# A change to a kernel

A Trainium2 kernel in raw Bass. Each change is traced through the code before it is run; then its result is given, and at the end why.

## The inputs

From the reference program:

~~~python
kernel_name = 'mk_vit_tower_d1_tok_img768_r4_28b017'
~~~

The reference program's inputs, by name, type and shape:

~~~text
x: float32 [64, 3, 224, 224]
L0_tok_W: float32 [192, 768]
L0_tok_b: float32 [192]
L0_tok_class_token: float32 [1, 192]
L0_tok_pos_embed: float32 [197, 192]
L0_attn_w_q: float32 [8, 192, 96]
L0_attn_w_k: float32 [8, 192, 96]
L0_attn_w_v: float32 [8, 192, 96]
L0_attn_w_o: float32 [8, 96, 192]
L0_attn_rel_emb: float32 [8, 199, 96, 1]
L0_ffn_qkv_w: float32 [192, 2304]
L0_ffn_qkv_b: float32 [2304]
L0_ffn_q_norm_w: float32 [64]
L0_ffn_q_norm_b: float32 [64]
L0_ffn_k_norm_w: float32 [64]
L0_ffn_k_norm_b: float32 [64]
L0_ffn_wg_w: float32 [192, 10]
L0_ffn_wg0_w: float32 [192, 2]
L0_ffn_wg1_w: float32 [192, 2]
L0_ffn_proj_w: float32 [768, 192]
L0_ffn_proj_b: float32 [192]
~~~

## The kernel

This version passes the check below. Parts that the changes do not touch are left out, as marked.

~~~python
from contextlib import ExitStack
import concourse.bass as bass
from concourse import mybir
ALU = mybir.AluOpType
ACT = mybir.ActivationFunctionType
AX = mybir.AxisListType
F32 = mybir.dt.float32
F32R = mybir.dt.float32r
IMAGES, CHANNELS, SIDE = 64, 3, 224
GRID = 14
PATCH = SIDE // GRID
DIM = 192
PATCHES = GRID * GRID
SEQ = PATCHES + 1
AH, AD = 8, 96
FH, FD = 12, 64
SHARED = 2
ROUTED = FH - SHARED
TOPK = 2
MAX_DIST = 100
LN_EPS = 1e-5
FLT_EPS = 1.1920929e-07
TILES = 2
HALF = PATCHES // TILES
ROWS = HALF + 1
COLS = TILES * ROWS
KEYS = (ROWS, HALF)
TILE_AT = (slice(0, ROWS), slice(ROWS, COLS))
PW = PATCH // 2
TOK_K = CHANNELS * PATCH
QK_W = 2 * FH * FD
V_W = FH * FD
GATES_W = 2 + SHARED + ROUTED
W1_W = 3 * AH * AD
W2_W = QK_W + V_W + GATES_W
CHUNK = 512
VCHUNK = 384
HEADS = AH + FH
AG, FG = AH // 2, FH // 2
LAG = 3
FILL = {
# ... lines 42 to 44 left out
    15: [("v1", 0, 0)], 16: [("v1", 0, 1)], 17: [("v1", 1, 0)], 18: [("v1", 1, 1)], 19: [("qk2", 0, 0)],
}
EARLY = [("qk2", 0, 0)]
PREP = {s: ("qk1", s + 1) for s in range(AH - 1)}
PREP |= {AH - 1 + 2 * j: ("ft", j) for j in range(FG)}
PREP |= {10: ("x1t",), 16: ("x2t",), HEADS - 1: ("qk1", 0)}
BANK_ORDER = [u for s in range(HEADS) for u in FILL.get(s, []) + ([PREP[s]] if s in PREP else [])]
assert len(BANK_ORDER) % 2 == 0
BANK_USES = len(BANK_ORDER) // 2
BANK_USE = {name: n for n, name in enumerate(BANK_ORDER)}
V2_ORDER = [name[1:] for name in BANK_ORDER if name[0] == "v2"]
DVE_STEPS = 50
class Turn:
    def __init__(self, k, parity, half, att, ffn, tok, proj, before):
        self.k, self.p, self.half = k, parity, half
        self.att, self.ffn, self.tok, self.proj = att, ffn, tok, proj
        self.before = before
    def has(self, name):
        if name[0] in ("tok", "x1t", "v1") or name == ("qk1", 0):
            return self.tok
        if name[0] in ("qk1", "out", "x2t") or name in EARLY:
            return self.att
        return self.proj if name[0] == "proj" else self.ffn
    def head(self, g):
        if g < 0:
            return self.before.head(g + HEADS) if self.before else None
        return self.att if g < AH else self.ffn
def turns_before():
    t = Turn(-1, 1, 0, False, False, True, False, None)
    yield t
    t = Turn(0, 0, 0, True, False, True, False, t)
    yield t
    yield Turn(1, 1, 0, True, True, True, False, t)
def loop_turn(it, p):
    full = Turn(None, None, None, True, True, True, True, None)
    return Turn(it * 2 + (2 + p), p, it + 1, True, True, True, True, full)
LOOPS = (IMAGES - 4) // 2
def turns_after():
    t = Turn(None, None, None, True, True, True, True, None)
    for k in range(2 + 2 * LOOPS, IMAGES + 2):
        t = Turn(k, k % 2, k // 2, k < IMAGES, k <= IMAGES, k < IMAGES - 1, True, t)
        yield t
LAST_STEP = 12
def steps_of(t):
    last = isinstance(t.k, int) and t.k == IMAGES + 1
    return range(LAST_STEP + 1 if last else HEADS)
class Steps:
    def __init__(self, sem, base=0):
        self.sem, self.base, self.n = sem, base, 0
    def mark(self, ins):
        ins.then_inc(self.sem, 1)
        self.n += 1
    def value(self):
        return self.base + self.n
def vit_kernel(nc, x, tok_w, tok_b, cls, pos, w_q, w_k, w_v, w_o, rel_emb, qkv_w, qkv_b,
               qn_w, qn_b, kn_w, kn_b, wg, wg0, wg1, proj_w, proj_b, out):
    ext_w = 2 * (SEQ - 1) + 1
    dist_dram = nc.dram_tensor("dist_ext", (AH, SEQ, ext_w), F32, kind="Internal").ap()
    with ExitStack() as ctx:
        def sb(name, shape, dt=F32):
            return ctx.enter_context(nc.sbuf_tensor(name, shape, dt))
        def ps(name, shape):
            return ctx.enter_context(nc.psum_tensor(name, shape, F32))
        def sem(name):
            return ctx.enter_context(nc.semaphore(name))
        ident = sb("ident", [128, 128])
# ... lines 111 to 121 left out
        aff = sb("aff", [128, 4])
        ximg = sb("ximg", [2 * TOK_K, GRID, SIDE])
        h0 = [sb(f"h0_{p}", [ROWS, TILES, DIM]) for p in range(2)]
        h1 = sb("h1", [ROWS, TILES, DIM])
        h1b = [sb(f"h1b{p}", [ROWS, TILES, DIM]) for p in range(2)]
        osb = [sb(f"osb{p}", [ROWS, TILES, DIM]) for p in range(2)]
        xn = [sb(f"xn{n}", [ROWS, TILES, DIM + 64]) for n in (1, 2)]
        xh = [sb(f"xh{n}", [128, 2, COLS], F32R) for n in (1, 2)]
        xl = [sb(f"xl{n}", [128, COLS], F32R) for n in (1, 2)]
        values = sb("values", [128, 2, TILES * V_W])
        v1, v2 = (values[0:ROWS, n, :].rearrange("p (t e) -> p t e", t=TILES) for n in range(2))
        qkt = [sb(f"qkt{i}", [AD, 2, COLS]) for i in range(2)]
        logits = [sb(f"logits{i}", [ROWS, TILES, COLS]) for i in range(2)]
        prob = [sb(f"prob{i}", [ROWS, TILES, COLS]) for i in range(4)]
        negmax = [sb(f"negmax{i}", [ROWS, 2 * TILES]) for i in range(4)]
        psumr = [sb(f"rowsum{i}", [ROWS, TILES]) for i in range(4)]
# ... lines 138 to 143 left out
        sq_full = sb("sq", [128, QK_W])
        sq = sq_full[0:ROWS, :]
        ss = sb("ss", [ROWS, TILES, 2 * FH])
        qz = [[sb(f"qz{i}{a}", [128, COLS]) for a in range(2)] for i in range(2)]
        kt = [sb(f"kt{i}", [128, COLS]) for i in range(2)]
        bn = [sb(f"bn{n}", [ROWS, TILES, 6]) for n in (1, 2)]
        mv = [sb(f"mv{n}", [ROWS, TILES, 2]) for n in (1, 2)]
        var = [sb(f"var{n}", [ROWS, TILES]) for n in (1, 2)]
# ... lines 152 to 170 left out
        bank_s = [ps(f"bank_s{i}", [128, 512]) for i in range(2)]
# ... lines 172 to 195 left out
        s_var, s_rstd, s_xn, s_xhi, s_xlo = (
            [sem(f"s_{what}{n}") for n in (1, 2)] for what in ("var", "rstd", "xn", "xhi", "xlo"))
# ... lines 198 to 200 left out
        s_score = sem("s_score")
        s_logit = sem("s_logit")
        s_max = sem("s_max")
        s_exp = sem("s_exp")
        s_rec = sem("s_rec")
        s_prob = sem("s_prob")
        s_pt = sem("s_pt")
# ... lines 208 to 218 left out
        s_glog = sem("s_glog")
        s_gexp = sem("s_gexp")
        s_ft = sem("s_ft")
        s_fk = sem("s_fk")
        s_osb = sem("s_osb")
        s_out = [sem(f"s_out{p}") for p in range(2)]
        def ev(img, per_image, n):
            return img * per_image + n + 1
        def head_ev(t, g):
            return (t.k + 1) * HEADS + (g + 2)
        def pair_ev(t, u):
            return (t.k + 1) * (HEADS // 2) + (u + 2)
        def pass_over(eng, sem_, value):
            eng.wait_ge(sem_, value - 1)
            eng.sem_inc(sem_, 1)
        def q_bank(name):
            return bank_q[BANK_USE[name] % 2]
        def q_full(eng, t, name):
            n = BANK_USE[name]
            eng.wait_ge(s_q_full[n % 2], (t.k + 1) * BANK_USES + (n // 2 + 1))
        def q_wait_free(eng, t, name):
            n = BANK_USE[name]
            value = (t.k + 1) * BANK_USES + n // 2
            if not isinstance(value, int) or value > 0:
                eng.wait_ge(s_q_free[n % 2], value)
        def q_filled(ins, name):
            ins.then_inc(s_q_full[BANK_USE[name] % 2], 1)
        def q_free(eng, name, done, value):
            eng.wait_ge(done, value)
            eng.sem_inc(s_q_free[BANK_USE[name] % 2], 1)
        block = ctx.enter_context(nc.Block())
        x_rows = x.rearrange("n c (i r) w -> n c r i w", r=PATCH)
        N_MISC = 4 + 2 + 2 + 1 + 8 + 2 + AH + FG
        N_ZEROED = 3 + 7 + 4
        @block.sync
        def _(sp):
            def load_w1(dst_rows, src_rows):
                n = src_rows.stop - src_rows.start
                for k, w in enumerate((w_q, w_k, w_v)):
                    for dst, at in dst_rows:
                        o = dst[at:at + n, k * AH * AD:(k + 1) * AH * AD].rearrange("e (h d) -> e h d", h=AH)
                        sp.dma_start(o, w[:, src_rows, :].rearrange("h e d -> e h d")).then_inc(s_stage1, 16)
# ... lines 261 to 303 left out
            def load_x(img):
                for g in range(2):
                    for c in range(CHANNELS):
                        part = slice(g * TOK_K + c * PATCH, g * TOK_K + (c + 1) * PATCH)
                        w = SIDE - g * PW
                        src = x_rows[img, c, :, :, g * PW:SIDE] if isinstance(img, int) else \
                            x_rows[bass.ds(img, 1), c, :, :, g * PW:SIDE].rearrange("n r i w -> (n r) i w")
                        sp.dma_start(ximg[part, :, 0:w], src).then_inc(s_x, 16)
# ... lines 312 to 315 left out
            def turn(t):
                if t.proj:
                    img = t.k - 2
                    sp.wait_ge(s_osb, ev(img, TILES, 1) + 1)
                    at = (lambda a, b: out[img, a:b, :]) if isinstance(img, int) else \
                        (lambda a, b: out[bass.ds(img, 1), a:b, :].rearrange("n s e -> (n s) e"))
                    o = osb[t.p]
                    sp.dma_start(at(1, ROWS), o[0:HALF, 0, :]).then_inc(s_out[t.p], 16)
                    sp.dma_start(at(0, 1), o[HALF:ROWS, 0, :]).then_inc(s_out[t.p], 16)
                    sp.dma_start(at(ROWS, SEQ), o[0:HALF, 1, :]).then_inc(s_out[t.p], 16)
                if t.tok and not (isinstance(t.k, int) and t.k + 2 >= IMAGES):
                    q_full(sp, t, ("tok", 1))
                    load_x(t.k + 2)
# ... lines 329 to 338 left out
        def _(pe):
# ... lines 340 to 350 left out
            r1 = 2 * MAX_DIST - 1 - 128
            nc.tensor.transpose(bank_s[0][0:AH, 0:128], rel_sum[:, 0, :], ident[:, :]).then_inc(s_rel_t, 1)
            nc.tensor.transpose(bank_s[1][0:AH, 0:r1], rel_sum[0:r1, 1, :], ident[0:r1, 0:r1]).then_inc(s_rel_t, 1)
            def embed(bank, r):
                for w in range(PW):
                    cols = ximg[:, r * 7:(r + 1) * 7, :].rearrange("k i (j w) -> k i j w", w=PATCH)[:, :, :, w]
                    ins = nc.tensor.matmul(bank[0:HALF, 0:DIM], cols, wtok[:, w, :],
                                           start=(w == 0), stop=(w == PW - 1))
                return ins
            def transpose_x(bank, n):
                for t in range(TILES):
                    nc.tensor.transpose(bank[:, t * ROWS:(t + 1) * ROWS], xn[n][:, t, 0:128], ident[0:ROWS, 0:ROWS])
                    ins = nc.tensor.transpose(bank[:, COLS + t * ROWS:COLS + (t + 1) * ROWS],
                                              xn[n][:, t, 128:256], ident[0:ROWS, 0:ROWS])
                return ins
            def terms(n, w):
                hi_a, lo_a, hi_c, lo_c = w
                return [(xh[n][:, 0, :], lo_a), (xl[n][:, :], hi_a), (xh[n][:, 1, :], lo_c),
                        (xh[n][:, 1, :], hi_c), (xh[n][:, 0, :], hi_a)]
            def rows_by(bank_out, n, w, t, cols):
                tt = terms(n, w)
                for i, (a, b) in enumerate(tt):
                    ins = nc.tensor.matmul(bank_out, a[:, TILE_AT[t]], b[:, cols], start=(i == 0), stop=(i == len(tt) - 1))
                return ins
# ... lines 375 to 435 left out
            def fill_or_pass(t, name):
                if t.has(name):
                    fill(t, name)
                else:
                    q_wait_free(pe, t, name)
                    pe.sem_inc(s_q_full[BANK_USE[name] % 2], 1)
                    pe.sem_inc(s_q_free[BANK_USE[name] % 2], 1)
            def score(t, g):
                if not t.head(g):
                    return pass_over(pe, s_score, head_ev(t, g))
                if AH > g - 2 >= 0 and t.att:
                    pe.wait_ge(s_logit, ev(t.k, AH, g - 2))
                else:
                    pe.wait_ge(s_exp, head_ev(t, g - 2))
                if g < AH:
                    pe.wait_ge(s_qkt, ev(t.k, AH, g))
                    q, k = qkt[g % 2][:, 0, :], qkt[g % 2][:, 1, :]
                else:
                    j = (g - AH) // 2
                    pe.wait_ge(s_fk, ev(t.k - 1, FG, j))
                    q, k = qz[j % 2][g % 2], kt[j % 2][:, :]
                for r in range(TILES):
                    ins = nc.tensor.matmul(bank_s[g % 2][0:ROWS, r * COLS:(r + 1) * COLS], q[:, TILE_AT[r]], k,
                                           start=True, stop=True)
                ins.then_inc(s_score, 1)
            def transpose_p(t, g):
                if t.head(g) is None:
                    return None
                if not t.head(g):
                    return pass_over(pe, s_pt, head_ev(t, g))
                pe.wait_ge(s_prob, head_ev(t, g))
                pe.wait_ge(s_pte[g % 2], pair_ev(t, g // 2 - 1))
                for kt_ in range(TILES):
                    for r in range(TILES):
                        ins = nc.tensor.transpose(
                            bank_t[g % 2][0:ROWS, kt_ * COLS + r * ROWS:kt_ * COLS + (r + 1) * ROWS],
                            prob[g % 4][:, r, TILE_AT[kt_]], ident[0:ROWS, 0:ROWS])
                ins.then_inc(s_pt, 1)
            def mix(t, g):
                if t.head(g) is None:
                    return None
                if not t.head(g):
                    return pass_over(pe, s_pv, head_ev(t, g))
                pe.wait_ge(s_pte[g % 2], pair_ev(t, g // 2))
                u = g // 2
                if g % 2 == 0:
                    pe.wait_ge(s_ctx, pair_ev(t, u - 2))
                bank = bank_c[u % 2]
                gg = g % HEADS
                if gg < AH:
                    o, v = bank[0:AD, (g % 2) * COLS:(g % 2 + 1) * COLS], v1
                    cols = slice(gg * AD, (gg + 1) * AD)
                    if gg == 0:
                        pe.wait_ge(s_v1, ev(t.k, 4, 3))
                else:
                    f = gg - AH
                    o, v = bank[(f % 2) * 64:(f % 2) * 64 + 64, 0:COLS], v2
                    cols = slice(f * FD, (f + 1) * FD)
                    if f == 0:
                        pe.wait_ge(s_v2, ev(t.k - 1, 4, 3))
                for kt_ in range(TILES):
                    n = KEYS[kt_]
                    ins = nc.tensor.matmul(o, v[0:n, kt_, cols], probt[g % 2][0:n, kt_, :],
                                           start=(kt_ == 0), stop=(kt_ == 1))
                ins.then_inc(s_pv, 1)
            def turn(t):
                for s in steps_of(t):
                    for name in FILL.get(s, []):
                        fill_or_pass(t, name)
                    transpose_p(t, s - LAG)
                    mix(t, s - LAG - 1)
                    if s in PREP:
                        fill_or_pass(t, PREP[s])
                    score(t, s)
            for s in (s_score, s_pt, s_pv):
                pe.sem_inc(s, 1)
# ... lines 512 to 521 left out
        def _(act):
            def split_weights(tiles, first, n):
                for i, st in enumerate((stage_a, stage_c)):
                    act.wait_ge(s_staged, first + i + 1)
                    nc.scalar.activation(tiles[2 * i][:, :], st[:, 0:n], ACT.Copy).then_inc(s_whi, 1)
# ... lines 527 to 540 left out
            def split_hi(t, name, n):
                q_full(act, t, name)
                nc.scalar.activation(xh[n][:, :, :].rearrange("p a n -> p (a n)"), q_bank(name)[:, 0:2 * COLS],
                                     ACT.Copy).then_inc(s_xhi[n], 1)
            def qk_copy(t, h):
                name = ("qk1", h)
                img = t.k + 1 if h == 0 else t.k
                q_full(act, t, name)
                act.wait_ge(s_score, head_ev(t, h - 2 if h >= 2 else AH - 1 if h == 0 else -1))
                nc.scalar.activation(qkt[h % 2][:, :, :].rearrange("p a n -> p (a n)"),
                                     q_bank(name)[0:AD, 0:2 * COLS], ACT.Copy).then_inc(s_qkt, 1)
                q_free(act, name, s_qkt, ev(img, AH, h))
            def turned(t, j):
                name = ("ft", j)
                q_full(act, t, name)
                act.wait_ge(s_score, head_ev(t, AH + 2 * (j - 2) + 1 if j >= 2 else -1))
                bank = q_bank(name)
                for a in range(2):
                    r = slice(64 * a, 64 * a + 64)
                    ins = nc.scalar.activation(qz[j % 2][a][r, :], bank[r, 0:COLS], ACT.Identity,
                                               bias=aff[r, 1:2], scale=aff[r, 0:1])
                ins.then_inc(s_ft, 1)
            def exps(t, g):
                if not t.head(g):
                    return pass_over(act, s_exp, head_ev(t, g))
                act.wait_ge(s_max, head_ev(t, g))
                act.wait_ge(s_pt, head_ev(t, g - 4))
                for r in range(TILES):
                    a = logits[g % 2][:, r, 0:SEQ] if g < AH else bank_s[g % 2][0:ROWS, r * COLS:r * COLS + SEQ]
                    ins = nc.scalar.activation(prob[g % 4][:, r, 0:SEQ], a, ACT.Exp,
                                               bias=negmax[g % 4][:, r:r + 1],
                                               accum_out=psumr[g % 4][:, r:r + 1])
                ins.then_inc(s_exp, 1)
            def pt_copy(t, g):
                if g % 2 or t.head(g) is None:
                    return None
                if not t.head(g):
                    return pass_over(act, s_pte[0], pair_ev(t, g // 2))
                act.wait_ge(s_pt, head_ev(t, g))
                act.wait_ge(s_pv, head_ev(t, g - 2))
                nc.scalar.activation(probt[0][:, :, :].rearrange("p a n -> p (a n)"),
                                     bank_t[0][0:ROWS, 0:2 * COLS], ACT.Copy).then_inc(s_pte[0], 1)
            def ctx_copy(t, u):
                if t.head(2 * u) is None:
                    return None
                if not t.head(2 * u):
                    return pass_over(act, s_ctx, pair_ev(t, u))
                act.wait_ge(s_pv, head_ev(t, 2 * u + 1))
                uu = u % (HEADS // 2)
                if uu < AG:
                    nc.scalar.activation(ctx1[:, 2 * uu:2 * uu + 2, :].rearrange("p a n -> p (a n)"),
                                         bank_c[u % 2][0:AD, 0:2 * COLS], ACT.Copy).then_inc(s_ctx, 1)
                else:
                    nc.scalar.activation(ctx2[:, uu - AG, :], bank_c[u % 2][:, 0:COLS],
                                         ACT.Copy).then_inc(s_ctx, 1)
            def squares(t, r):
                act.wait_ge(s_qk2, ev(t.k - 1, 6, r * 3 + 2))
                if r == 1:
                    act.wait_ge(s_ss, ev(t.k - 1, TILES, 0))
                nc.scalar.activation(sq[:, :], qk2[:, r, :], ACT.Square).then_inc(s_sq, 1)
            def turn(t):
                for s in steps_of(t):
                    if s % 2 == 0:
                        ctx_copy(t, (s - LAG - 3) // 2)
                    pt_copy(t, s - LAG)
                    if s in PREP and t.has(PREP[s]):
                        name = PREP[s]
                        if name[0] == "qk1":
                            qk_copy(t, name[1])
                        elif name[0] == "ft":
                            turned(t, name[1])
                        else:
                            split_hi(t, name, 0 if name[0] == "x1t" else 1)
                    exps(t, s)
                    if t.ffn and s in (1, 3):
                        squares(t, s // 2)
                    if t.ffn and s == 6:
                        act.wait_ge(s_glog, t.k)
                        nc.scalar.activation(gexp[:, :, 0:GATES_W], glog[:, :, 0:GATES_W],
                                             ACT.Exp).then_inc(s_gexp, 1)
# ... lines 621 to 630 left out
        def _(dve):
            chain = Steps(s_dve)
            def step(ins):
                chain.mark(ins)
                return ins
            def ready(apart=False):
                dve.wait_ge(s_dve, chain.value())
                if apart:
                    dve.sem_inc(s_apart, 1)
# ... lines 640 to 664 left out
            def split_weights(tiles, first, n):
                for i, st in enumerate((stage_a, stage_c)):
                    dve.wait_ge(s_whi, first + i + 1)
                    for half in range(2):
                        cols = slice(half * (n // 2), (half + 1) * (n // 2))
                        nc.vector.tensor_tensor(tiles[2 * i + 1][:, cols], st[:, cols],
                                                tiles[2 * i][:, cols].bitcast(F32), ALU.subtract).then_inc(s_wlo, 1)
# ... lines 672 to 692 left out
            def statistics(h, n):
                for r in range(TILES):
                    step(nc.vector.bn_stats(bn[n][:, r, :], h[:, r, :]))
                ready(apart=True)
                for r in range(TILES):
                    step(nc.vector.bn_aggr(mv[n][:, r, :], bn[n][:, r, :]))
                ready()
                nc.vector.tensor_scalar(var[n][:, :], mv[n][:, :, 1], LN_EPS, None, ALU.add).then_inc(s_var[n], 1)
            def normalise(h, n, img):
                dve.wait_ge(s_rstd[n], img + 1)
                for r in range(TILES):
                    step(nc.vector.tensor_scalar(xn[n][:, r, 0:DIM], h[:, r, :], mv[n][:, r, 0:1],
                                                 rstd[n][:, r:r + 1], ALU.subtract, ALU.mult))
                ready()
                nc.vector.tensor_copy(xn[n][:, :, DIM:], xn[n][:, :, 128:DIM]).then_inc(s_xn[n], 1)
            def split_lo(t, name, n, img):
                dve.wait_ge(s_xhi[n], img + 1)
                bank = q_bank(name)
                step(nc.vector.tensor_tensor(xl[n][:, :], bank[:, 0:COLS], xh[n][:, 0, :].bitcast(F32), ALU.subtract))
                nc.vector.tensor_tensor(xh[n][64:128, 1, :], bank[64:128, COLS:2 * COLS],
                                        xh[n][64:128, 1, :].bitcast(F32), ALU.subtract).then_inc(s_xlo[n], 1)
                q_free(dve, name, s_xlo[n], img + 1)
            def by_tile(bank, rows, n):
                return bank[0:rows, 0:TILES * n].rearrange("p (t e) -> p t e", t=TILES)
            two = lambda a: a[:, :, 0:4].rearrange("p t (s n) -> p t s n", s=2)
# ... lines 718 to 737 left out
            def v_copy(t, name):
                _, r, c = name
                q_full(dve, t, name)
                if (r, c) == (0, 0):
                    dve.wait_ge(s_pv, head_ev(t, AH - 1))
                nc.vector.tensor_copy(v1[:, r, c * VCHUNK:(c + 1) * VCHUNK],
                                      q_bank(name)[0:ROWS, 0:VCHUNK]).then_inc(s_v1, 1)
                q_free(dve, name, s_v1, ev(t.k + 1, 4, r * 2 + c))
            def turned_keys(t, j):
                name = ("ft", j)
                dve.wait_ge(s_ft, ev(t.k - 1, FG, j))
                dve.wait_ge(s_score, head_ev(t, AH + 2 * (j - 2) + 1 if j >= 2 else -1))
                nc.vector.tensor_scalar(kt[j % 2][:, :], q_bank(name)[:, COLS:2 * COLS], aff[:, 2:3], aff[:, 3:4],
                                        ALU.mult, ALU.add).then_inc(s_fk, 1)
                q_free(dve, name, s_fk, ev(t.k - 1, FG, j))
            def variance(t, r):
                dve.wait_ge(s_sq, ev(t.k - 1, TILES, r))
                nc.vector.reduce_sum(ss[:, r, :], sq[:, :].rearrange("p (h d) -> p h d", d=FD),
                                     AX.X).then_inc(s_ss, 1)
                dve.wait_ge(s_ss, ev(t.k - 1, TILES, r))
                nc.vector.tensor_scalar(ss[:, r, :], ss[:, r, :], 1.0 / FD, LN_EPS, ALU.mult,
                                        ALU.add).then_inc(s_qvar, 1)
            def normalise_qk(t, r):
                dve.wait_ge(s_qrstd, ev(t.k - 1, TILES, r))
                view = qk2[:, r, :].rearrange("p (h d) -> p h d", d=FD)
                nc.vector.tensor_tensor(view, view, ss[:, r, :].unsqueeze(2).to_broadcast([ROWS, 2 * FH, FD]),
                                        ALU.mult).then_inc(s_qn, 1)
            def gate_logits(t):
                lg = glog
                step(nc.vector.tensor_reduce(gmax[:, :, 0:2], two(lg), AX.X, ALU.max))
                step(nc.vector.tensor_reduce(gmax[:, :, 2:3], lg[:, :, 4:14], AX.X, ALU.max))
                ready()
                step(nc.vector.tensor_tensor(two(lg), two(lg), b2(gmax), ALU.subtract))
                ready()
                nc.vector.tensor_tensor(lg[:, :, 4:14], lg[:, :, 4:14], b10(gmax[:, :, 2:3]),
                                        ALU.subtract).then_inc(s_glog, 1)
# ... lines 774 to 813 left out
            def maxes(t, g):
                if not t.head(g):
                    return pass_over(dve, s_max, head_ev(t, g))
                dve.wait_ge(s_score, head_ev(t, g))
                bank = bank_s[g % 2]
                nm = negmax[g % 4]
                if g < AH:
                    dve.wait_ge(s_exp, head_ev(t, g - 2))
                    dve.sem_inc(s_apart, 1)
                    for r in range(TILES):
                        ins = nc.vector.tensor_tensor_reduce(
                            logits[g % 2][:, r, 0:SEQ], bank[0:ROWS, r * COLS:r * COLS + SEQ],
                            dist[:, r, g, 0:SEQ], 1.0, -3.0e38, ALU.add, ALU.max, nm[:, 2 + r:3 + r])
                    ins.then_inc(s_logit, 1)
                    dve.wait_ge(s_logit, ev(t.k, AH, g))
                    nc.vector.tensor_scalar(nm[:, 0:TILES], nm[:, 2:4], -1.0, None, ALU.mult).then_inc(s_max, 1)
                else:
                    dve.wait_ge(s_exp, head_ev(t, g - 4))
                    nc.vector.tensor_reduce(nm[:, 0:TILES], bank[0:ROWS, 0:2 * COLS]
                                            .rearrange("p (t k) -> p t k", t=TILES)[:, :, 0:SEQ],
                                            AX.X, ALU.max, negate=True).then_inc(s_max, 1)
            def recip(t, g):
                if t.head(g) is None:
                    return None
                if not t.head(g):
                    return pass_over(dve, s_rec, head_ev(t, g))
                dve.wait_ge(s_exp, head_ev(t, g))
                dve.wait_ge(s_prob, head_ev(t, g - 4))
                if g % HEADS < AH:
                    nc.vector.reciprocal(rec[g % 4][:, :], psumr[g % 4][:, :]).then_inc(s_rec, 1)
                else:
                    step(nc.vector.reciprocal(psumr[g % 4][:, :], psumr[g % 4][:, :]))
                    ready()
                    nc.vector.tensor_tensor(rec[g % 4][:, :], psumr[g % 4][:, :], gate[:, :, g % HEADS - AH],
                                            ALU.mult).then_inc(s_rec, 1)
            def pt_copy(t, g):
                if g % 2 == 0 or t.head(g) is None:
                    return None
                if not t.head(g):
                    return pass_over(dve, s_pte[1], pair_ev(t, g // 2))
                dve.wait_ge(s_pt, head_ev(t, g))
                dve.wait_ge(s_pv, head_ev(t, g - 2))
                nc.vector.tensor_copy(probt[1][:, :, :].rearrange("p a n -> p (a n)"),
                                      bank_t[1][0:ROWS, 0:2 * COLS]).then_inc(s_pte[1], 1)
            def new_h(t, r):
                q_full(dve, t, ("tok", r))
                step(nc.vector.tensor_tensor(h0[1 - t.p][0:HALF, r, :], q_bank(("tok", r))[0:HALF, 0:DIM],
                                             posb[0:HALF, r, :], ALU.add))
                q_free(dve, ("tok", r), s_dve, chain.value())
                if r == 1:
                    statistics(h0[1 - t.p], 0)
            def attended(t, r):
                q_full(dve, t, ("out", r))
                if r == 0 and not (isinstance(t.k, int) and t.k == 0):
                    dve.wait_ge(s_h1b, t.k)
                nc.vector.tensor_tensor(h1[:, r, :], q_bank(("out", r))[0:ROWS, 0:DIM], h0[t.p][:, r, :],
                                        ALU.add).then_inc(s_h1, 1)
                q_free(dve, ("out", r), s_h1, ev(t.k, TILES, r))
                if r == 1:
                    statistics(h1, 1)
            def output(t, r):
                q_full(dve, t, ("proj", r))
                if r == 0:
                    dve.wait_ge(s_out[t.p], (t.half - 1) * 48 + 16)
                    dve.wait_ge(s_h1b, t.k - 1)
                nc.vector.tensor_tensor(osb[t.p][:, r, :], q_bank(("proj", r))[0:ROWS, 0:DIM], h1b[t.p][:, r, :],
                                        ALU.add).then_inc(s_osb, 1)
                q_free(dve, ("proj", r), s_osb, ev(t.k - 2, TILES, r) + 1)
            def turn(t):
                for s in steps_of(t):
                    for name in FILL.get(s, []):
                        if name[0] in ("qk2", "v2") and t.has(name):
                            add_bias(t, name)
                        if name[0] == "proj" and t.proj:
                            output(t, name[1])
                        if name[0] == "tok" and t.tok:
                            new_h(t, name[1])
                        if name[0] == "out" and t.att:
                            attended(t, name[1])
                        if name[0] == "v1" and t.tok:
                            v_copy(t, name)
                    if s == 9 and t.tok:
                        normalise(h0[1 - t.p], 0, t.k + 1)
                    if s == 15 and t.att:
                        normalise(h1, 1, t.k)
                    pt_copy(t, s - LAG)
                    recip(t, s - 1)
                    if s in PREP and t.has(PREP[s]):
                        name = PREP[s]
                        if name[0] == "x1t":
                            split_lo(t, name, 0, t.k + 1)
                        if name[0] == "x2t":
                            split_lo(t, name, 1, t.k)
                    maxes(t, s)
                    if t.ffn:
                        if s in PREP and PREP[s][0] == "ft":
                            turned_keys(t, PREP[s][1])
                        if s in (2, 4):
                            variance(t, s // 2 - 1)
                        if s in (5, 6):
                            normalise_qk(t, s - 5)
                        if s == 5:
                            gate_logits(t)
                        if s == 7:
                            gates_select(t)
                        if s == 8:
                            gates_scale(t)
# ... lines 921 to 934 left out
        def _(pool):
            nc.gpsimd.memset(ident[:, :], 0.0).then_inc(s_ident, 1)
            nc.gpsimd.memset(eps_pow[:, :], -0.5).then_inc(s_ident, 1)
            pool.wait_ge(s_ident, 2)
            nc.gpsimd.affine_select(out=ident[:, :], in_=ident[:, :], compare_op=ALU.not_equal, fill=1.0,
                                    base=0, pattern=[[-1, 128]], channel_multiplier=1).then_inc(s_ident, 1)
            zeros = [posb[96:ROWS, 1, :], h0[0][96:ROWS, 1, :], dist[:, 1, :, :]]
            zeros += [qz[i][a][64 * (1 - a):64 * (2 - a), :] for i in range(2) for a in range(2)]
            zeros += [pr[:, :, SEQ:COLS] for pr in prob]
            for n, z in enumerate(zeros):
                pool.wait_ge(s_ident, 3 + n)
                nc.gpsimd.memset(z, 0.0).then_inc(s_ident, 1)
            pool.wait_ge(s_ident, N_ZEROED)
            def rsqrt(ready, value, done, a, b, n):
                pool.wait_ge(ready, value)
                nc.gpsimd.tensor_tensor(b, a, eps_pow[0:ROWS, 0:n], ALU.pow).then_inc(done, 1)
            def scale(t, g):
                if t.head(g) is None:
                    return None
                if not t.head(g):
                    return pass_over(pool, s_prob, head_ev(t, g))
                pool.wait_ge(s_rec, head_ev(t, g))
                pr = prob[g % 4][:, :, 0:SEQ]
                nc.gpsimd.tensor_tensor(pr, pr, rec[g % 4][:, :].unsqueeze(2).to_broadcast([ROWS, TILES, SEQ]),
                                        ALU.mult).then_inc(s_prob, 1)
            def turn(t):
                for s in steps_of(t):
                    if s == 8 and t.tok:
                        rsqrt(s_var[0], t.k + 2, s_rstd[0], var[0][:, :], rstd[0][:, :], TILES)
                    if s == 14 and t.att:
                        rsqrt(s_var[1], t.k + 1, s_rstd[1], var[1][:, :], rstd[1][:, :], TILES)
                    scale(t, s - 1)
                    if s in (2, 4) and t.ffn:
                        r = s // 2 - 1
                        rsqrt(s_qvar, ev(t.k - 1, TILES, r), s_qrstd, ss[:, r, :], ss[:, r, :], 2 * FH)
                    if s == 18 and t.att:
                        pool.wait_ge(s_h1, ev(t.k, TILES, 1))
                        if t.proj:
                            pool.wait_ge(s_osb, ev(t.k - 2, TILES, 1) + 1)
                        nc.gpsimd.tensor_tensor(h1b[t.p][:, :, :], h1[:, :, :],
                                                bproj[:, :].unsqueeze(1).to_broadcast([ROWS, TILES, DIM]),
                                                ALU.add).then_inc(s_h1b, 1)
            pool.sem_inc(s_prob, 1)
            for t in turns_before():
# ... lines 979 to 984 left out
_INS = ["x", "L0_tok_W", "L0_tok_b", "L0_tok_class_token", "L0_tok_pos_embed", "L0_attn_w_q", "L0_attn_w_k",
# ... lines 986 to 988 left out
_OUTS = [((IMAGES, SEQ, DIM), "float32")]
def kernel(**inputs):
# ... lines 991 to 996 left out
    for name in _INS:
        a = _np.ascontiguousarray(inputs[name])
        arrays[f"in_{name}_dram"] = a
        args.append(nc.dram_tensor(f"in_{name}_dram", a.shape, _mybir.dt.from_np(a.dtype), kind="ExternalInput").ap())
    for i, (shape, dtype) in enumerate(_OUTS):
        dt = _mybir.dt.from_np(_np.dtype(dtype))
        args.append(nc.dram_tensor(f"out_{i}_dram", shape, dt, kind="ExternalOutput").ap())
# ... lines 1004 to 1008 left out
~~~

## The check

Each version is built for the chip and then run in the instruction-level simulator with its race detector on. The run must end, and the outputs must be finite and agree with the reference within bounds. A version can fail by a data race, a semaphore race, a deadlock, NaN or inf, wrong values, a read of memory that it has not written, or a refusal by the build. The simulator fills memory that was never written with NaN and refuses most reads of bytes that still belong to an earlier tile.

## Change 1, to the kernel above

~~~diff
--- before.py
+++ after.py
@@ -45,15 +45,16 @@
     15: [("v1", 0, 0)], 16: [("v1", 0, 1)], 17: [("v1", 1, 0)], 18: [("v1", 1, 1)], 19: [("qk2", 0, 0)],
 }
 EARLY = [("qk2", 0, 0)]
-PREP = {s: ("qk1", s + 1) for s in range(AH - 1)}
-PREP |= {AH - 1 + 2 * j: ("ft", j) for j in range(FG)}
-PREP |= {10: ("x1t",), 16: ("x2t",), HEADS - 1: ("qk1", 0)}
-BANK_ORDER = [u for s in range(HEADS) for u in FILL.get(s, []) + ([PREP[s]] if s in PREP else [])]
+PREP = {s: [("qk1", s + 1)] for s in range(AH - 1)}
+PREP |= {7: [("ft", 0)], 11: [("x1t",)], 17: [("x2t",)], HEADS - 1: [("qk1", 0)]}
+PREP |= {AH - 2 + 2 * j: [("ft", j)] for j in range(1, FG)}
+BANK_ORDER = [u for s in range(HEADS) for u in FILL.get(s, []) + PREP.get(s, [])]
 assert len(BANK_ORDER) % 2 == 0
 BANK_USES = len(BANK_ORDER) // 2
 BANK_USE = {name: n for n, name in enumerate(BANK_ORDER)}
 V2_ORDER = [name[1:] for name in BANK_ORDER if name[0] == "v2"]
-DVE_STEPS = 50
+STACK_STEPS = {7: [0, 1]} | {AH - 2 + f: [f] for f in range(2, FH)}
+DVE_STEPS = 74
 class Turn:
     def __init__(self, k, parity, half, att, ffn, tok, proj, before):
         self.k, self.p, self.half = k, parity, half
@@ -124,14 +125,12 @@
         h0 = [sb(f"h0_{p}", [ROWS, TILES, DIM]) for p in range(2)]
         h1 = sb("h1", [ROWS, TILES, DIM])
         h1b = [sb(f"h1b{p}", [ROWS, TILES, DIM]) for p in range(2)]
-        osb = [sb(f"osb{p}", [ROWS, TILES, DIM]) for p in range(2)]
-        xn = [sb(f"xn{n}", [ROWS, TILES, DIM + 64]) for n in (1, 2)]
+        xn = sb("xn", [ROWS, TILES, DIM + 64])
         xh = [sb(f"xh{n}", [128, 2, COLS], F32R) for n in (1, 2)]
         xl = [sb(f"xl{n}", [128, COLS], F32R) for n in (1, 2)]
         values = sb("values", [128, 2, TILES * V_W])
         v1, v2 = (values[0:ROWS, n, :].rearrange("p (t e) -> p t e", t=TILES) for n in range(2))
         qkt = [sb(f"qkt{i}", [AD, 2, COLS]) for i in range(2)]
-        logits = [sb(f"logits{i}", [ROWS, TILES, COLS]) for i in range(2)]
         prob = [sb(f"prob{i}", [ROWS, TILES, COLS]) for i in range(4)]
         negmax = [sb(f"negmax{i}", [ROWS, 2 * TILES]) for i in range(4)]
         psumr = [sb(f"rowsum{i}", [ROWS, TILES]) for i in range(4)]
@@ -144,8 +143,8 @@
         sq_full = sb("sq", [128, QK_W])
         sq = sq_full[0:ROWS, :]
         ss = sb("ss", [ROWS, TILES, 2 * FH])
-        qz = [[sb(f"qz{i}{a}", [128, COLS]) for a in range(2)] for i in range(2)]
-        kt = [sb(f"kt{i}", [128, COLS]) for i in range(2)]
+        turned_qk = sb("turned_qk", [128, 2, COLS])
+        stack = [[sb(f"stack{i}{a}", [128, 3, COLS], F32R) for a in range(2)] for i in range(2)]
         bn = [sb(f"bn{n}", [ROWS, TILES, 6]) for n in (1, 2)]
         mv = [sb(f"mv{n}", [ROWS, TILES, 2]) for n in (1, 2)]
         var = [sb(f"var{n}", [ROWS, TILES]) for n in (1, 2)]
@@ -219,7 +218,8 @@
         s_glog = sem("s_glog")
         s_gexp = sem("s_gexp")
         s_ft = sem("s_ft")
-        s_fk = sem("s_fk")
+        s_stack = sem("s_stack")
+        s_dup = sem("s_dup")
         s_osb = sem("s_osb")
         s_out = [sem(f"s_out{p}") for p in range(2)]
         def ev(img, per_image, n):
@@ -319,7 +319,7 @@
                     sp.wait_ge(s_osb, ev(img, TILES, 1) + 1)
                     at = (lambda a, b: out[img, a:b, :]) if isinstance(img, int) else \
                         (lambda a, b: out[bass.ds(img, 1), a:b, :].rearrange("n s e -> (n s) e"))
-                    o = osb[t.p]
+                    o = h1b[t.p]
                     sp.dma_start(at(1, ROWS), o[0:HALF, 0, :]).then_inc(s_out[t.p], 16)
                     sp.dma_start(at(0, 1), o[HALF:ROWS, 0, :]).then_inc(s_out[t.p], 16)
                     sp.dma_start(at(ROWS, SEQ), o[0:HALF, 1, :]).then_inc(s_out[t.p], 16)
@@ -359,9 +359,9 @@
                 return ins
             def transpose_x(bank, n):
                 for t in range(TILES):
-                    nc.tensor.transpose(bank[:, t * ROWS:(t + 1) * ROWS], xn[n][:, t, 0:128], ident[0:ROWS, 0:ROWS])
+                    nc.tensor.transpose(bank[:, t * ROWS:(t + 1) * ROWS], xn[:, t, 0:128], ident[0:ROWS, 0:ROWS])
                     ins = nc.tensor.transpose(bank[:, COLS + t * ROWS:COLS + (t + 1) * ROWS],
-                                              xn[n][:, t, 128:256], ident[0:ROWS, 0:ROWS])
+                                              xn[:, t, 128:256], ident[0:ROWS, 0:ROWS])
                 return ins
             def terms(n, w):
                 hi_a, lo_a, hi_c, lo_c = w
@@ -452,11 +452,16 @@
                     q, k = qkt[g % 2][:, 0, :], qkt[g % 2][:, 1, :]
                 else:
                     j = (g - AH) // 2
-                    pe.wait_ge(s_fk, ev(t.k - 1, FG, j))
-                    q, k = qz[j % 2][g % 2], kt[j % 2][:, :]
+                    pe.wait_ge(s_stack, ev(t.k - 1, FH, g - AH))
+                    pe.wait_ge(s_dup, ev(t.k - 1, FH, g - AH))
+                    st = stack[j % 2][g % 2]
                 for r in range(TILES):
-                    ins = nc.tensor.matmul(bank_s[g % 2][0:ROWS, r * COLS:(r + 1) * COLS], q[:, TILE_AT[r]], k,
-                                           start=True, stop=True)
+                    o = bank_s[g % 2][0:ROWS, r * COLS:(r + 1) * COLS]
+                    if g < AH:
+                        ins = nc.tensor.matmul(o, q[:, TILE_AT[r]], k, start=True, stop=True)
+                    else:
+                        nc.tensor.matmul(o, st[:, 0, TILE_AT[r]], st[:, 1, :], start=True, stop=False)
+                        ins = nc.tensor.matmul(o, st[:, 0, TILE_AT[r]], st[:, 2, :], start=False, stop=True)
                 ins.then_inc(s_score, 1)
             def transpose_p(t, g):
                 if t.head(g) is None:
@@ -504,8 +509,8 @@
                         fill_or_pass(t, name)
                     transpose_p(t, s - LAG)
                     mix(t, s - LAG - 1)
-                    if s in PREP:
-                        fill_or_pass(t, PREP[s])
+                    for name in PREP.get(s, []):
+                        fill_or_pass(t, name)
                     score(t, s)
             for s in (s_score, s_pt, s_pv):
                 pe.sem_inc(s, 1)
@@ -553,20 +558,30 @@
             def turned(t, j):
                 name = ("ft", j)
                 q_full(act, t, name)
+                if j > 0:
+                    act.wait_ge(s_stack, ev(t.k - 1, FH, 2 * j - 1))
+                else:
+                    act.wait_ge(s_score, head_ev(t, -1))
+                bank = q_bank(name)
+                for n in range(2):
+                    nc.scalar.activation(turned_qk[:, n, :], bank[:, n * COLS:(n + 1) * COLS], ACT.Identity,
+                                         bias=aff[:, 2 * n + 1:2 * n + 2],
+                                         scale=aff[:, 2 * n:2 * n + 1]).then_inc(s_ft, 1)
+                q_free(act, name, s_ft, ev(t.k - 1, FH, 2 * j + 1))
+            def double_keys(t, f):
+                j, a = f // 2, f % 2
+                own, other = slice(64 * a, 64 * a + 64), slice(64 * (1 - a), 64 * (2 - a))
+                act.wait_ge(s_ft, ev(t.k - 1, FH, 2 * j + 1))
                 act.wait_ge(s_score, head_ev(t, AH + 2 * (j - 2) + 1 if j >= 2 else -1))
-                bank = q_bank(name)
-                for a in range(2):
-                    r = slice(64 * a, 64 * a + 64)
-                    ins = nc.scalar.activation(qz[j % 2][a][r, :], bank[r, 0:COLS], ACT.Identity,
-                                               bias=aff[r, 1:2], scale=aff[r, 0:1])
-                ins.then_inc(s_ft, 1)
+                nc.scalar.activation(stack[j % 2][a][other, 1, :], turned_qk[own, 1, :], ACT.Copy).then_inc(s_dup, 1)
             def exps(t, g):
                 if not t.head(g):
                     return pass_over(act, s_exp, head_ev(t, g))
                 act.wait_ge(s_max, head_ev(t, g))
-                act.wait_ge(s_pt, head_ev(t, g - 4))
+                if g >= AH:
+                    act.wait_ge(s_pt, head_ev(t, g - 4))
                 for r in range(TILES):
-                    a = logits[g % 2][:, r, 0:SEQ] if g < AH else bank_s[g % 2][0:ROWS, r * COLS:r * COLS + SEQ]
+                    a = prob[g % 4][:, r, 0:SEQ] if g < AH else bank_s[g % 2][0:ROWS, r * COLS:r * COLS + SEQ]
                     ins = nc.scalar.activation(prob[g % 4][:, r, 0:SEQ], a, ACT.Exp,
                                                bias=negmax[g % 4][:, r:r + 1],
                                                accum_out=psumr[g % 4][:, r:r + 1])
@@ -603,8 +618,9 @@
                     if s % 2 == 0:
                         ctx_copy(t, (s - LAG - 3) // 2)
                     pt_copy(t, s - LAG)
-                    if s in PREP and t.has(PREP[s]):
-                        name = PREP[s]
+                    for name in PREP.get(s, []):
+                        if not t.has(name):
+                            continue
                         if name[0] == "qk1":
                             qk_copy(t, name[1])
                         elif name[0] == "ft":
@@ -612,6 +628,9 @@
                         else:
                             split_hi(t, name, 0 if name[0] == "x1t" else 1)
                     exps(t, s)
+                    for f in STACK_STEPS.get(s, []):
+                        if t.ffn:
+                            double_keys(t, f)
                     if t.ffn and s in (1, 3):
                         squares(t, s // 2)
                     if t.ffn and s == 6:
@@ -701,10 +720,10 @@
             def normalise(h, n, img):
                 dve.wait_ge(s_rstd[n], img + 1)
                 for r in range(TILES):
-                    step(nc.vector.tensor_scalar(xn[n][:, r, 0:DIM], h[:, r, :], mv[n][:, r, 0:1],
+                    step(nc.vector.tensor_scalar(xn[:, r, 0:DIM], h[:, r, :], mv[n][:, r, 0:1],
                                                  rstd[n][:, r:r + 1], ALU.subtract, ALU.mult))
                 ready()
-                nc.vector.tensor_copy(xn[n][:, :, DIM:], xn[n][:, :, 128:DIM]).then_inc(s_xn[n], 1)
+                nc.vector.tensor_copy(xn[:, :, DIM:], xn[:, :, 128:DIM]).then_inc(s_xn[n], 1)
             def split_lo(t, name, n, img):
                 dve.wait_ge(s_xhi[n], img + 1)
                 bank = q_bank(name)
@@ -743,13 +762,18 @@
                 nc.vector.tensor_copy(v1[:, r, c * VCHUNK:(c + 1) * VCHUNK],
                                       q_bank(name)[0:ROWS, 0:VCHUNK]).then_inc(s_v1, 1)
                 q_free(dve, name, s_v1, ev(t.k + 1, 4, r * 2 + c))
-            def turned_keys(t, j):
-                name = ("ft", j)
-                dve.wait_ge(s_ft, ev(t.k - 1, FG, j))
+            def stacks(t, f):
+                j, a = f // 2, f % 2
+                own, other = slice(64 * a, 64 * a + 64), slice(64 * (1 - a), 64 * (2 - a))
+                st = stack[j % 2][a]
+                dve.wait_ge(s_ft, ev(t.k - 1, FH, 2 * j + 1))
                 dve.wait_ge(s_score, head_ev(t, AH + 2 * (j - 2) + 1 if j >= 2 else -1))
-                nc.vector.tensor_scalar(kt[j % 2][:, :], q_bank(name)[:, COLS:2 * COLS], aff[:, 2:3], aff[:, 3:4],
-                                        ALU.mult, ALU.add).then_inc(s_fk, 1)
-                q_free(dve, name, s_fk, ev(t.k - 1, FG, j))
+                step(nc.vector.tensor_copy(st[own, 0:2, :], turned_qk[own, :, :]))
+                ready()
+                step(nc.vector.tensor_tensor(st[other, 0, :], turned_qk[own, 0, :], st[own, 0, :].bitcast(F32),
+                                             ALU.subtract))
+                nc.vector.tensor_tensor(st[own, 2, :], turned_qk[own, 1, :], st[own, 1, :].bitcast(F32),
+                                        ALU.subtract).then_inc(s_stack, 1)
             def variance(t, r):
                 dve.wait_ge(s_sq, ev(t.k - 1, TILES, r))
                 nc.vector.reduce_sum(ss[:, r, :], sq[:, :].rearrange("p (h d) -> p h d", d=FD),
@@ -818,11 +842,11 @@
                 bank = bank_s[g % 2]
                 nm = negmax[g % 4]
                 if g < AH:
-                    dve.wait_ge(s_exp, head_ev(t, g - 2))
+                    dve.wait_ge(s_pt, head_ev(t, g - 4))
                     dve.sem_inc(s_apart, 1)
                     for r in range(TILES):
                         ins = nc.vector.tensor_tensor_reduce(
-                            logits[g % 2][:, r, 0:SEQ], bank[0:ROWS, r * COLS:r * COLS + SEQ],
+                            prob[g % 4][:, r, 0:SEQ], bank[0:ROWS, r * COLS:r * COLS + SEQ],
                             dist[:, r, g, 0:SEQ], 1.0, -3.0e38, ALU.add, ALU.max, nm[:, 2 + r:3 + r])
                     ins.then_inc(s_logit, 1)
                     dve.wait_ge(s_logit, ev(t.k, AH, g))
@@ -874,9 +898,8 @@
             def output(t, r):
                 q_full(dve, t, ("proj", r))
                 if r == 0:
-                    dve.wait_ge(s_out[t.p], (t.half - 1) * 48 + 16)
                     dve.wait_ge(s_h1b, t.k - 1)
-                nc.vector.tensor_tensor(osb[t.p][:, r, :], q_bank(("proj", r))[0:ROWS, 0:DIM], h1b[t.p][:, r, :],
+                nc.vector.tensor_tensor(h1b[t.p][:, r, :], q_bank(("proj", r))[0:ROWS, 0:DIM], h1b[t.p][:, r, :],
                                         ALU.add).then_inc(s_osb, 1)
                 q_free(dve, ("proj", r), s_osb, ev(t.k - 2, TILES, r) + 1)
             def turn(t):
@@ -892,22 +915,21 @@
                             attended(t, name[1])
                         if name[0] == "v1" and t.tok:
                             v_copy(t, name)
-                    if s == 9 and t.tok:
+                    if s == 10 and t.tok:
                         normalise(h0[1 - t.p], 0, t.k + 1)
-                    if s == 15 and t.att:
+                    if s == 16 and t.att:
                         normalise(h1, 1, t.k)
                     pt_copy(t, s - LAG)
                     recip(t, s - 1)
-                    if s in PREP and t.has(PREP[s]):
-                        name = PREP[s]
-                        if name[0] == "x1t":
+                    for name in PREP.get(s, []):
+                        if name[0] == "x1t" and t.tok:
                             split_lo(t, name, 0, t.k + 1)
-                        if name[0] == "x2t":
+                        if name[0] == "x2t" and t.att:
                             split_lo(t, name, 1, t.k)
                     maxes(t, s)
                     if t.ffn:
-                        if s in PREP and PREP[s][0] == "ft":
-                            turned_keys(t, PREP[s][1])
+                        for f in STACK_STEPS.get(s, []):
+                            stacks(t, f)
                         if s in (2, 4):
                             variance(t, s // 2 - 1)
                         if s in (5, 6):
@@ -939,7 +961,7 @@
             nc.gpsimd.affine_select(out=ident[:, :], in_=ident[:, :], compare_op=ALU.not_equal, fill=1.0,
                                     base=0, pattern=[[-1, 128]], channel_multiplier=1).then_inc(s_ident, 1)
             zeros = [posb[96:ROWS, 1, :], h0[0][96:ROWS, 1, :], dist[:, 1, :, :]]
-            zeros += [qz[i][a][64 * (1 - a):64 * (2 - a), :] for i in range(2) for a in range(2)]
+            zeros += [stack[i][a][64 * (1 - a):64 * (2 - a), 2, :].bitcast(F32) for i in range(2) for a in range(2)]
             zeros += [pr[:, :, SEQ:COLS] for pr in prob]
             for n, z in enumerate(zeros):
                 pool.wait_ge(s_ident, 3 + n)
@@ -970,7 +992,7 @@
                     if s == 18 and t.att:
                         pool.wait_ge(s_h1, ev(t.k, TILES, 1))
                         if t.proj:
-                            pool.wait_ge(s_osb, ev(t.k - 2, TILES, 1) + 1)
+                            pool.wait_ge(s_out[t.p], (t.half - 1) * 48 + 64)
                         nc.gpsimd.tensor_tensor(h1b[t.p][:, :, :], h1[:, :, :],
                                                 bproj[:, :].unsqueeze(1).to_broadcast([ROWS, TILES, DIM]),
                                                 ALU.add).then_inc(s_h1b, 1)
~~~

### Trace

1. The hunks in order.
- `PREP` becomes lists: ft0 at step 7, ft1..ft5 at 8, 10, 12, 14, 16, x1t at 11, x2t at 17. `STACK_STEPS` and `DVE_STEPS = 74` are new.
- `osb` and `logits` go. `xn` becomes one buffer.
- `qz`, `kt` give way to `turned_qk` (F32) and `stack[i][a]` ([128, 3, COLS], F32R).
- `s_fk` gives way to `s_stack`, `s_dup`.
- The output DMAs read `h1b[t.p]`.
- `transpose_x` reads `xn`.
- `score` issues two matmuls per row tile from `stack`.
- The PE turn loops over `PREP` lists.
- ScalarE: `turned` writes `turned_qk` and frees the bank, `double_keys` is new, `exps` works in place on `prob`.
- The ScalarE turn calls `double_keys`.
- `normalise` writes `xn`.
- `stacks` replaces `turned_keys`.
- `maxes` writes `prob` and waits on `s_pt`.
- `output` adds in place into `h1b`. `normalise` moves to steps 10 and 16.
- GpSimd zeroes plane 2 of `stack` and waits on `s_out`.

2. Counts. ROWS = 99, COLS = 198. `PREP` holds 7 + 4 + 5 = 16 names, as before (7 + 6 + 3), with no key collision. `STACK_STEPS` gives f = 0, 1 at step 7 and f = 2..11 at steps 8..17. Each `stacks` calls `step` twice, so 12 × 2 = 24 and 50 + 24 = 74, which agrees with `DVE_STEPS`. `zeros` keeps four entries in place of the four `qz` ones.

3. Semaphore values. `turned` increments `s_ft` twice per j, 12 per image. With img = t.k − 1, the wait `ev(t.k - 1, FH, 2 * j + 1)` is 12·img + 2j + 2: 2 for img 0, j 0, and 12 for j 5. `s_stack` and `s_dup` rise once per f, and `score` for g = 8 waits for 12·img + 1. The values match the increments.

4. Can the new waits form a cycle? PE at step 7 fills ft0, scores head 7, and at step 8 fills ft1 before `score(8)`. ScalarE step 7 runs `turned(0)`, `exps(7)`, `double_keys(0)`, `double_keys(1)`. VectorE step 7 runs `maxes(7)`, then `stacks(0)`, `stacks(1)`, which need only `s_ft` and score −1. `turned(1)` at step 8 waits on `s_stack` for f = 1, given at step 7. For f = 4 (step 10, j = 2) the wait is `head_ev(t, 9)`, a score from step 9. For f = 11 (step 17) it is score 15. Every wait looks back to an earlier step or to earlier work of the same step. The slots waited for in `fill` and freed in `add_bias` are left out and cannot be traced.

5. Reuse of `turned_qk` against VectorE. `turned(j)` waits for `s_stack` of f = 2j − 1. That increment sits on the last `tensor_tensor` of `stacks`, behind the other reads on the VectorE queue. For j = 0 the wait is score −1, head 19 of the turn before, which itself waited on `s_stack` and `s_dup` for f = 11. Both engines' reads are covered there.

6. Reuse of `turned_qk` against ScalarE's own read. `double_keys(1)` at step 7 reads `turned_qk[64:128, 1, :]` and increments `s_dup`. `turned(1)` at step 8 overwrites `turned_qk[:, 1, :]`. Is there a wait between them? `turned` waits on `q_full` and `s_stack` only. `ctx_copy(1)` waits for `mix(3)` and `q_full` for the PE fill of ft1, both ahead of `score(8)`, the first instruction that waits on `s_dup`. No semaphore chain links the read to the write. For j = 2, `double_keys(3)` at step 9 is followed by `turned(2)` at step 10, ahead of score 11, so the gap recurs. This is a write after a read on one queue. The Trainium skill, page "PSUM — Partial Sum Buffer", calls the ScalarE queue strict FIFO, which is issue order; on completion of the read it does not say. A possible race, not a certain one.

7. Writers of `stack[j % 2][a]`. With own/other halves: the VectorE copy writes `st[own, 0:2, :]`, the first subtract `st[other, 0, :]`, the second `st[own, 2, :]`, and ScalarE `[other, 1, :]`. GpSimd zeroes `[other, 2, :]`. All six regions have a writer and are disjoint. Overwrites wait on score `AH + 2 * (j - 2) + 1`, the last reader of that slot pair. The product is qhi·khi + qlo·khi + qhi·klo, which drops only lo·lo. Both inputs of each subtract start at `own`.

8. Is the new matmul operand legal? `st` is an F32R tile, and `matmul(o, st[:, 0, TILE_AT[r]], st[:, 1, :], ...)` has 99 stationary and 198 moving columns, into one bank. The groups r = 0 and r = 1 run one after the other, so the second `start=True` clears bits only of a finished group. Plane 2 is different: `stack[i][a][...].bitcast(F32)` is written by `nc.gpsimd.memset` through an F32 view, and `st[:, 2, :]` then reads all 128 partitions as F32R. In the printed code every other F32R matmul operand (`xh`, `xl`) is written under its F32R type, and `bitcast(F32)` appears on reads only. The Trainium skill, page "DMA: Bandwidth & Descriptors", notes that a float32r destination always casts, so the type is treated as a rounded format. On an F32 write feeding an F32R matmul it does not say. This producer and consumer type mismatch is present in every build and stays open.

9. `prob` in place. `maxes(g)` for g < AH waits on `s_pt` for g − 4, the transpose that last read the slot; that one followed `s_prob`, `s_rec` and `s_exp` of g − 4, which also covers `negmax[g % 4]` and `psumr`. `exps` follows through `s_max`, which follows `s_logit`. The dropped `s_exp` wait guarded `logits`, which is gone, and `negmax[g % 4]`, which is covered as above. Closed.

10. Single `xn`. `normalise` at step 16 overwrites what the x1t transposes read at step 11; VectorE's `split_lo` at step 11 waits on `s_xhi[0]`, which follows `q_full`. The step 10 write follows `split_lo` at step 17 of the turn before. Both directions are ordered.

11. `h1b` as output. For t.k = 2, half = 1, GpSimd waits for `s_out[0]` ≥ 64; the old wait of 16 at half = 1 shows a base of 16, and three DMAs add 48. For t.k = 4 it is 112. The DMAs follow `s_osb`, so the replaced wait is implied. `output` waits for `s_h1b` ≥ t.k − 1, the write of turn k − 2. The increments arrive in full before the next DMA set.

12. Weighing. The semaphore counts, the waits and the arithmetic hold. Two points stay open: the F32-typed memset feeding the F32R operand `st[:, 2, :]` (step 8), and the unguarded ScalarE overwrite of `turned_qk` (step 6). The first is independent of schedule and would be met at build time, before any run; the second is only possible and arises at step 8 of turn 1. The forecast is a refusal by the build, with a data race on `turned_qk` next.

Verdict before the run: the build refuses it (chance of passing: 27 in 100).

### Result

The version failed with a data race.

~~~text
RaceCondition: Single-core race (core 0)
WRITE(turned_qk) without proper synchronization with prior op READ(turned_qk) which is Activation instruction #105, but this WRITE is only synchronized with Activation instructions through #102.
Prior Instruction I-5115 : ACT Activation wait:S[s_score]>=41 out=[dt.float32r@stack00_set+38214:[[594, 64], [1, 198]]] in=[dt.float32@turned_qk_set+198:[[396, 64], [1, 198]], 0, 1, 0] func=ActivationFunctionType.Copy  update:S[s_dup]++1
Current Instruction I-5124 : ACT Activation out=[dt.float32@turned_qk_set+198:[[396, 128], [1, 198]]] in=[dt.float32@bank_q0_set+198:[[512, 128], [1, 198]], dt.float32@aff_set+3:[[4, 128], [1, 1]], dt.float32@aff_set+2:[[4, 128], [1, 1]], 0] func=ActivationFunctionType.Identity  update:S[s_ft]++1
~~~

## Trying a fix

Step 6 found it. I-5115, writing `stack00`, is `double_keys(0)` in turn 1, and I-5124 is `turned(1)`; activation #105 lies beyond the covered #102. A completion wait inside `double_keys` covers every f.

~~~diff
--- before.py
+++ after.py
@@ -575,4 +575,5 @@
                 act.wait_ge(s_score, head_ev(t, AH + 2 * (j - 2) + 1 if j >= 2 else -1))
                 nc.scalar.activation(stack[j % 2][a][other, 1, :], turned_qk[own, 1, :], ACT.Copy).then_inc(s_dup, 1)
+                act.wait_ge(s_dup, ev(t.k - 1, FH, f))
             def exps(t, g):
                 if not t.head(g):
~~~

The wait asks for 12·img + f + 1, exactly what the copy just issued brings `s_dup` to, so every later `turned` follows the read and no cycle arises. The copy itself depends only on earlier waits, and no tile or step count changes. The left-out lines and a second fault behind the first, in the `h1b` output path or the F32-typed zeroing of plane 2, remain the risk. A pass is more likely than not. Chance of passing: 79 in 100.

The patched version passed the check.

The run confirms that waiting for each copy's completion closes the reported fault; it was not run on a chip. An `s_dup` wait for f = 2j − 1 in `turned` for j > 0 would order the reported overwrite. The wait after an odd copy could also stand in the next `turned`.

## Why change 1 failed

The rule comes from the message: between ScalarE activations queue order does not count, and an overwrite needs a wait or an explicit drain that covers the earlier read, on its own engine too. Before the change `turned` wrote `qz` directly, which ScalarE never read back, behind an `s_score` wait for PE's reads. Harm on a chip is not settled: the Trainium skill, page "VectorE: DVE Perf Modes", measures stale same-engine reads after writes, which is the opposite order.

The trace in hindsight. Step 6 found the gap, then closed with "A possible race, not a certain one". It left open whether issue order on one queue is enough, and step 12 set the race behind a point called "independent of schedule". The missing wait is absent on every schedule, and the printed code has an engine wait for its own earlier instructions, as in `ready()` and, in `maxes`, `dve.wait_ge(s_logit, ev(t.k, AH, g))`. Step 6 named `double_keys(1)`; the message names `double_keys(0)`, which has the same gap.

Step 8 kept the F32 memset of `stack[...].bitcast(F32)` open on no stated rule: the cited note concerns DMA casts. Step 12 then ranked it first as "met at build time". The failing version was built and run, and the patched version keeps that memset and passed.

Step 5's claim for j = 0 needs one limit: in turn 1 the turn before has no ffn heads, so no earlier read exists there. The counts in steps 2, 3 and 11 recount correctly.

To carry over. When a change adds a scratch buffer that one engine both reads and later overwrites, list every reader's semaphore and check that the overwriting instruction is ordered after each by a wait or an explicit drain, its own engine's included. An established missing wait ranks above a refusal for which no rule can be quoted.
